# A change to a kernel

A Trainium2 kernel in raw Bass. Each change is traced through the code before it is run; then its result is given, and at the end why.

## The inputs

From the reference program:

~~~python
kernel_name = 'mk_xattn_ffn_d4_seqx_r8_8e31cc'
~~~

The reference program's inputs, by name, type and shape:

~~~text
x: float32 [32, 128, 128]
ctx_2048: float32 [32, 128, 256]
itok_Bx1_68_817: int32 [32, 1]
mask_BxS2_if0: int32 [32, 128]
mask_BxS2_ik0: int32 [32, 128]
mask_BxS2_fk1: float32 [32, 128]
L0_xattn_b: float32 [128]
L0_ffn_w1: float32 [8, 128, 512]
L0_ffn_w2: float32 [8, 512, 128]
L1_xattn_W_in: float32 [128, 128]
L1_xattn_b_in: float32 [128]
L1_xattn_g_res: float32 [128]
L1_xattn_g_init: float32 [256]
L1_ffn_attention_mask: float32 [4, 1, 512, 512]
L1_ffn_position_ids: int32 [4, 512]
L1_ffn_router_w: float32 [128, 1]
L1_ffn_router_b: float32 [1]
L1_ffn_wq: float32 [128, 128]
L1_ffn_wk: float32 [128, 128]
L1_ffn_wv: float32 [128, 128]
L1_ffn_wo: float32 [128, 128]
L1_ffn_w1: float32 [128, 512]
L1_ffn_w2: float32 [512, 128]
L1_ffn_ln1: float32 [128]
L1_ffn_ln2: float32 [128]
L2_xattn_b: float32 [1]
L2_ffn_w1: float32 [512, 128]
L2_ffn_conv_w: float32 [512, 1, 3]
L2_ffn_conv_b: float32 [512]
L2_ffn_w2: float32 [128, 512]
L3_xattn_W_src: float32 [256, 256]
L3_xattn_b_src: float32 [256]
L3_xattn_W_tgt: float32 [128, 128]
L3_xattn_b_tgt: float32 [128]
L3_xattn_W_out: float32 [128, 256]
L3_xattn_b_out: float32 [128]
L3_ffn_norm1_w: float32 [128]
L3_ffn_norm2_w: float32 [128]
L3_ffn_Wq: float32 [128, 128]
L3_ffn_Wdkv: float32 [64, 128]
L3_ffn_Wuk: float32 [128, 64]
L3_ffn_Wuv: float32 [128, 64]
L3_ffn_Wo: float32 [128, 128]
L3_ffn_ln_g: float32 [64]
L3_ffn_ln_b: float32 [64]
L3_ffn_gate_w: float32 [4, 128]
L3_ffn_gate_b: float32 [4]
L3_ffn_W1: float32 [4, 512, 128]
L3_ffn_b1: float32 [4, 512]
L3_ffn_W2: float32 [4, 128, 512]
L3_ffn_b2: float32 [4, 128]
~~~

## The kernel

This version passes the check below. Parts that the changes do not touch are left out, as marked.

~~~python
import itertools
from contextlib import ExitStack
import numpy as np
import concourse.bass as bass
from concourse import mybir
F32 = mybir.dt.float32
BF16 = mybir.dt.bfloat16
I32 = mybir.dt.int32
ALU = mybir.AluOpType
ACT = mybir.ActivationFunctionType
AX = mybir.AxisListType
B, S, D = 32, 128, 128
# ... lines 13 to 16 left out
COL_TILES = 8
LATENT = 64
TILES, PER_TILE, SLOTS = 4, 8, 16
KEPT = int(0.125 * S) - 1
RING = 4
# ... lines 22 to 29 left out
    last = max(lag for lag, _ in work)
# ... lines 31 to 38 left out
def wait_reuse(engine, signal, item, depth, per_item=1):
# ... lines 40 to 42 left out
    engine.wait_ge(semaphore, item * per_item + (begun - (depth - 1) * per_item))
class Link:
    def __init__(self, engine, signal, item, per_item):
        self.engine, self.per_item, self.n = engine, per_item, 0
        self.sem, begun = signal
# ... lines 48 to 71 left out
class Seq:
    def __init__(self, engine, signal, counts):
        self.engine, self.sem, self.counts = engine, signal, counts
# ... lines 75 to 77 left out
    def count(self, instruction):
        self.counts[self.sem] = self.counts.get(self.sem, 0) + 1
        instruction.then_inc(self.sem, 1)
    def end(self):
        self.engine.wait_ge(self.sem, self.counts[self.sem])
BIASES = ("L0", "L2", "L3")
def build(nc, t_in, out):
    with ExitStack() as ctx_:
        sems = {}
        def sem(name):
            if name not in sems:
                sems[name] = ctx_.enter_context(nc.semaphore(name))
            return sems[name]
        begun = {}
        def after(name, n=0):
            return sem(name), n + begun.get(name, 0)
# ... lines 94 to 99 left out
        ident = sb("ident", [128, 128])
# ... lines 101 to 112 left out
        ps = ctx_.enter_context(nc.psum_tensor("ps", [128, 8, 512], F32))
# ... lines 114 to 119 left out
        sel_bias = sb("sel_bias", [128, 128], BF16)
# ... lines 121 to 123 left out
        probs = sb("probs", [128, 2, 16 * 128])
        v_wide = sb("v_wide", [128, 2, COL_TILES * 82])
        pv_pick = sb("pv_pick", [128, 2, 72])
        pv = sb("pv", [128, 2, 256])
        row32 = sb("row32", [128, 2, 128])
        neg_max = sb("neg_max", [128, RING, 16])
# ... lines 130 to 132 left out
        o_sb = sb("o_sb", [128, 2, 128])
        oT = sb("oT", [128, 2, 128])
# ... lines 135 to 145 left out
        def v_tile(slot, heads, tile, i):
            at = tile * 82 + 32 * i if heads == 16 else tile * 32
            return v_wide[:, slot, at:at + 32]
        moments_taken = {}
        def moments_vector(dve, kind, stats=None, n=B, beside=None):
# ... lines 151 to 176 left out
            dve.sem_inc(sem("variance"), 1)
# ... lines 178 to 182 left out
        def table_for(act, function):
            act.wait_ge(sem("ones_set"), 1)
            at = moments_taken["table"] = moments_taken.get("table", -1) + 1
# ... lines 186 to 191 left out
        def norm(dst, b, k=None):
            return nc.vector.tensor_scalar(dst, x_all[:, b, :], mean_all[:, bass.ts(b, 1)], inv_all[:, bass.ts(b, 1)],
                                           ALU.subtract, ALU.mult)
        def measure(dve, updated, b, rows=x_all):
            dve.wait_ge(updated[0], updated[1] + b + 1)
            nc.vector.bn_stats(stats_all[:, b, :], rows[:, b, :]).then_inc(sem("measured"), 1)
        def parts_of(heads):
            dh = D // heads
            per = 32 // dh
            return dh, per, per * 128
        TURN_LAG = {True: 8, False: 6}
        def turned_max(post):
# ... lines 204 to 214 stand in the diff
            return 3 + (4 * b + (g + 2) % 4) % 3 if BANKS[L] == "ring" else 2 + g % 2
        def attention_counts(L, count, heads, post):
            once = ([] if post else ["q_row"]) + ["nm_split", "v_ready", "q_masked", "kT_ready", "nmT_ready", "weighted", "pv_ready",
                    "o_scaled", "x_updated", "nm_link", "o_link"]
            once += ["oT_ready"] if post else []
            once += ["bias_set"] if L in BIASES else []
            counts = {n: count for n in once}
            counts.update({n: raw_jobs(L) * count for n in ("max_taken", "raw_scores")})
            counts.update({n: final_jobs(L) * count for n in ("scores", "probs_ready")})
            if L == "L4":
                counts["probs_masked"] = 2 * count
            counts.update({n: count + TURN_LAG[post] - 1 for n in ("first_turned", "last_turned")})
            if L in BIASES:
                counts["early_nmT"] = 2
            return counts
        def done(engine, name, item, count, each=1):
            if isinstance(item, int):
                if item < 0:
                    return
                item = min(item, count - 1)
            engine.wait_ge(*after(name, (item + 1) * each))
        def attention_vector(dve, L, count, heads, normalise, post):
            dh, per, N = parts_of(heads)
            H2 = heads // 2
            mask_at = 0 if heads == 16 else 4
            heads_mask = hmask[:, mask_at:mask_at + per].unsqueeze(2).broadcast_to([128, per, 128])
            if normalise:
# ... lines 242 to 247 stand in the diff
                        dve.wait_ge(*after("raw_scores", b * 4 + g + 1))
                        nc.vector.tensor_reduce(neg_max[:, k, per * g:per * g + per],
                                                ps[:, raw_bank(L, b, g), 0:N].rearrange("p (h k) -> p h k", h=per),
                                                AX.X, ALU.max, negate=True).then_inc(sem("max_taken"), 1)
                    return
                dve.wait_ge(*after("raw_scores", b * 2 + (u + 1)))
                nc.vector.tensor_reduce(neg_max[:, k, H2 * u:H2 * u + H2].rearrange("p (a h) -> p a h", a=2),
                                        ps[:, 4 * u:4 * u + 2, 0:N].rearrange("p a (h k) -> p a h k", h=per),
                                        AX.X, ALU.max, negate=True).then_inc(sem("max_taken"), 1)
            def take_qT(b, k):
                dve.wait_ge(*after("first_turned", b + 1))
                if not post:
                    if b < 2:
                        dve.wait_ge(*after("early_nmT", b + 1))
                    else:
                        done(dve, "nmT_ready", b - 2, count)
                done(dve, "scores", b - RING, count, final_jobs(L))
                nc.vector.tensor_tensor(qTm[:, k, 0:N].rearrange("p (i q) -> p i q", i=per),
                                        ps[:, 6, 0:128].unsqueeze(1).broadcast_to([128, per, 128]),
                                        heads_mask, ALU.mult).then_inc(sem("q_masked"), 1)
            def take_kT(b, k):
                dve.wait_ge(*after("first_turned", b + 1))
                if normalise:
                    nc.vector.tensor_scalar(kT[:, k, :], ps[:, 6, 128:256],
                                            k_scale[:, 0 if L == "L0" else 1, bass.ts(b, 1)], None,
                                            ALU.mult).then_inc(sem("kT_ready"), 1)
                elif L == "L1":
                    nc.vector.tensor_scalar(kT[:, k, :], ps[:, 6, 128:256], 8 ** -0.5, None,
                                            ALU.mult).then_inc(sem("kT_ready"), 1)
                else:
                    nc.vector.tensor_copy(kT[:, k, :], ps[:, 6, 128:256]).then_inc(sem("kT_ready"), 1)
            def take_oT(b, k):
                dve.wait_ge(*after("first_turned", b + 7))
                nc.vector.tensor_copy(oT[:, k % 2, :], ps[:, 6, 256:384]).then_inc(sem("oT_ready"), 1)
            def take_o(b, k):
# ... lines 283 to 285 left out
                dve.wait_ge(*after("last_turned", b + 6))
# ... lines 287 to 294 left out
                nc.vector.tensor_tensor(o, got[:, :, 0:dh], inv_den[:, k % 2, 0:heads].unsqueeze(2).broadcast_to(
                    [128, heads, dh]), ALU.mult).then_inc(sem("o_scaled"), 1)
            def add_post(b, k):
                dve.wait_ge(*after("first_turned", b + 8))
                stream = {"L1": x1_tiles, "L3": x_all, "L4": z_all}[L]
                dst = stream[:, b, :]
                nc.vector.tensor_tensor(dst, dst, ps[:, 6, 384:512], ALU.add).then_inc(sem("x_updated"), 1)
                if count == B:
                    measure(dve, after("x_updated"), b, stream)
                else:
                    dve.wait_ge(*after("x_updated", b + 1))
                    nc.vector.bn_stats(stat[:, b, :], x1_tiles[:, b, :]).then_inc(sem("tile_measured"), 1)
            batches = iter(range(B))
            def pass_on():
                for b in itertools.islice(batches, 3):
                    nc.vector.scalar_tensor_tensor(x_all[:, b, :], q_all[:, b, :], keep[:, b:b + 1], x_all[:, b, :],
                                                   ALU.mult, ALU.add).then_inc(sem("ga_passed"), 1)
            def step(items):
                def at(lag, stage, *more):
# ... lines 314 to 324 stand in the diff
                if L == "L1":
                    pass_on()
                if not post:
                    at(7, lambda b, k: measure(dve, after("x_updated"), b))
            whole_steps(dve, count, 8 if post else 7, step)
        def attention_gpsimd(pool, L, count, heads, raw):
            dh, per, N = parts_of(heads)
            post = not raw
            def copy_rows(b, k):
                if L == "L0":
# ... lines 335 to 342 left out
            def split_max(b, k):
# ... lines 344 to 347 left out
                pool.wait_ge(*after("max_taken", (b + 1) * raw_jobs(L)))
                done(pool, max_turned(post), b - 2, count)
                link(nc.gpsimd.tensor_copy(spots[:, :, :, 0], nm))
                nc.gpsimd.tensor_tensor(spots[:, :, :, 1], nm, spots[:, :, :, 0], ALU.subtract
                                        ).then_inc(sem("nm_split"), 1)
                link.end()
            def copy_v(b, k):
                src = ctx_all[:, b, D:C] if raw else kv_all[:, b, D:C]
                done(pool, "weighted", b - 2, count)
                nc.gpsimd.tensor_copy(v_blocks(k % 2, heads)[:, :, 0:dh],
                                      src.rearrange("p (h d) -> p h d", h=heads)).then_inc(sem("v_ready"), 1)
            def add_o(b, k):
                pool.wait_ge(*after("o_scaled", b + 1))
                nc.gpsimd.tensor_tensor(x_all[:, b, :], x_all[:, b, :], o_sb[:, k % 2, :],
                                        ALU.add).then_inc(sem("x_updated"), 1)
            def cut(b, k, u):
                part = probs[:, k % 2, 8 * u * 128:8 * (u + 1) * 128].rearrange("p (h q) -> p h q", h=8)
                pool.wait_ge(*after("probs_ready", (b * 2 + (2 - u)) * (final_jobs(L) // 2)))
# ... lines 366 to 373 left out
            if L == "L4":
                work += [(4, lambda b, k: cut(b, k, 1))]
            steps(pool, count, work)
        def attention_scalar(act, L, count, heads, raw, post):
            dh, per, N = parts_of(heads)
            def norm_q(b, k):
                if isinstance(b, int) and b == 0:
                    act.wait_ge(sem("shift_ready"), 1 if L == "L0" else 2)
                done(act, "first_turned", b - 2, count)
                nc.scalar.activation(row32[:, k % 2, :], x_all[:, b, :], ACT.Identity, bias=shift_all[:, bass.ts(b, 1)],
                                     scale=inv_all[:, bass.ts(b, 1)]).then_inc(sem("q_row"), 1)
            def take_nmT(b, k):
                act.wait_ge(*after(max_turned(post), b + 3))
                done(act, "scores", b - RING, count, final_jobs(L))
                if L in BIASES:
                    done(act, "raw_scores", b - 2, count, raw_jobs(L))
                nc.scalar.activation(nmT[:, k, :], turned_max(post), ACT.Copy).then_inc(sem("nmT_ready"), 1)
            def take_first_biases(t, slot):
                act.wait_ge(*after(max_turned(post), t))
                nc.scalar.activation(nmT[:, slot, :], turned_max(post), ACT.Copy).then_inc(sem("early_nmT"), 1)
# ... lines 394 to 399 stand in the diff
                        nc.scalar.activation(probs[:, k % 2, N * g:N * (g + 1)], ps[:, final_bank(L, b, g), 0:N],
                                             ACT.Exp, bias=bias).then_inc(sem("probs_ready"), 1)
                    return
                act.wait_ge(*after("scores", b * 2 + (2 - u)))
                nc.scalar.activation(probs[:, k % 2, 2 * N * u:2 * N * (u + 1)].rearrange("p (a n) -> p a n", a=2),
                                     ps[:, 2:4, 0:N], ACT.Exp, bias=bias).then_inc(sem("probs_ready"), 1)
            def take_pv(b, k):
                act.wait_ge(*after("weighted", b + 1))
                done(act, "last_turned", b + (6 - 2 - 1), count + TURN_LAG[post] - 1)
                nc.scalar.activation(pv[:, k % 2, :], ps[:, 7, 0:256], ACT.Copy).then_inc(sem("pv_ready"), 1)
            def square(b, k):
                context_loaded(act, b)
                if b >= 8:
                    act.wait_ge(sem("squares"), b - 7)
                nc.scalar.activation(q_all[:, 16 + 2 * (b % 8):18 + 2 * (b % 8), :].rearrange("p a d -> p (a d)"),
                                     ctx_all[:, b, :], ACT.Square, accum_out=ctx_sq[:, b:b + 1]
                                     ).then_inc(sem("squares"), 1)
            def step(items):
# ... lines 418 to 430 stand in the diff
            table_for(act, ACT.Exp)
            whole_steps(act, count, 5, step)
        def attention_tensor(pe, L, count, heads, mask_parts, mask, post_w):
            dh, per, N = parts_of(heads)
            post = post_w is not None
            raw = not post
            def query_rows(b, k):
                return row32[:, k % 2, :] if raw else qk_tiles[:, b, 0:128] if L == "L1" else q_all[:, b, :]
            def key_rows(b):
                return ctx_all[:, b, 0:D] if raw else qk_tiles[:, b, 128:256] if L == "L1" else kv_all[:, b, 0:D]
            cut_later = L == "L4"
            four = [128, per, 128]
            def raw_free(b, g):
                if raw_jobs(L) == 4:
                    if 4 * b + g >= 3:
                        pe.wait_ge(*after("max_taken", 4 * b + g - 2))
                elif b and g % 2 == 0:
                    pe.wait_ge(*after("max_taken", (b - 1) * 2 + g // 2 + 1))
            def final_free(b, g):
                if final_jobs(L) == 4:
                    job, held = 4 * b + (g + 2) % 4, 3 if BANKS[L] == "ring" else 2
                    if job >= held:
                        pe.wait_ge(*after("probs_ready", job - held + 1))
                elif g == 0:
                    pe.wait_ge(*after("probs_ready", b * 2 + 1))
                elif g == 2:
                    done(pe, "probs_ready", b - 1, count, 2)
            def rows_of(g):
# ... lines 459 to 486 stand in the diff
                        nc.tensor.matmul(dst, kT[rows_of(g), k, :], qTm[rows_of(g), k, 0:N],
# ... lines 488 to 513 stand in the diff
                    raw_free(b, a)
                    for part in range(mask_parts):
                        for j in range(4):
                            nc.tensor.matmul(ps[32 * j:32 * j + 32, raw_bank(L, b, a), 0:N], identb[:, 32 * j:32 * j + 32],
                                             mask(k, part).unsqueeze(1).broadcast_to(four), start=part == 0, stop=False,
                                             skip_group_check=True)
            def mask_whole(b, k):
                for a in range(2):
                    raw_free(b, 2 + a)
                    for part in range(mask_parts):
                        nc.tensor.matmul(ps[:, raw_bank(L, b, 2 + a), 0:N], identb[:], mask(k, part).unsqueeze(1).broadcast_to(four),
                                         start=part == 0, stop=False, skip_group_check=True)
            G, W, deep = heads // 2, heads // 2 * (dh + 1), heads // COL_TILES
            def turns(items):
                def item(lag):
                    return items[lag] if lag in items else None
                ahead = next(iter(items.items()))
                at_one = ahead[1][0] + ahead[0] - 1
                def max_read():
                    done(pe, "nmT_ready", at_one - 3, count)
                    if L in BIASES and at_one in (1, 2):
                        pe.wait_ge(*after("early_nmT", at_one))
                early = L in BIASES and at_one < 2
                def turn_max(last):
                    if not (item(3) or early):
                        return last
                    if L in BIASES and item(1):
                        done(pe, "bias_set", item(1)[0], count)
                    if item(3):
# ... lines 543 to 590 stand in the diff
                if post:
                    done(pe, "nmT_ready", b + 2, count)
                done(pe, "o_scaled", b - 1, count)
# ... lines 594 to 600 stand in the diff
                            last = nc.tensor.matmul(ps[32 * j:32 * j + 32, 7, 128 * half:128 * half + 128],
                                                    v_tile(k % 2, heads, 4 * half + j, i),
                                                    probs[:, k % 2, 128 * h:128 * h + 128], start=i == 0,
# ... lines 604 to 611 stand in the diff
                    mask_whole(*items[2])
                if 2 in items or 4 in items:
                    halves(items.get(2), items.get(4), 1)
                if 5 in items:
                    weighted(*items[5])
                if mask_parts and 1 in items:
                    mask_strips(*items[1])
                if L == "L0" and min(items) >= 3:
                    sum_products(pe, min(items) - 3)
            whole_steps(pe, count, TURN_LAG[post], step)
# ... lines 622 to 699 left out
        def turn_rows(pe):
            def stage(b, k):
                pe.wait_ge(*after("normed", b + 1))
                wait_reuse(pe, after("rowT"), b, 2)
                nc.tensor.transpose(ps[:, k % 2, 0:128], row32[:, k % 2, :], ident[:]).then_inc(sem("turned"), 1)
            return stage
        def turn_x(pe):
            def stage(b, k):
                wait_reuse(pe, after("rowT"), b, 2)
                nc.tensor.transpose(ps[:, k % 2, 0:128], x_all[:, b, :], ident[:]).then_inc(sem("turned"), 1)
# ... lines 710 to 717 left out
        def bias_spot(c, n=1):
            bank, at = ((0, 0), (0, 128), (0, 256), (0, 384), (1, 0), (1, 128), (1, 256), (1, 384), (2, 384))[c]
            return ps[0:3, bank, at:at + 128 * n]
        def sum_products(pe, part):
            if part == 0:
                pe.wait_ge(sem("l0_weights"), 32)
                pe.wait_ge(*after("max_taken", raw_jobs("L0") * B))
# ... lines 725 to 749 left out
        def ffn0_tensor(pe):
            def multiply(b, k):
                pe.wait_ge(*after("rowT", b + 1))
                wait_reuse(pe, after("added"), b, RING)
# ... lines 754 to 827 left out
        def depool_tensor(pe):
# ... lines 829 to 833 left out
            def counts(b, k):
# ... lines 835 to 843 left out
            def total(b, k):
# ... lines 845 to 848 left out
                dst = ps[:, 2 + k % 2, 0:128]
# ... lines 850 to 853 left out
            def turn(b, k):
                pe.wait_ge(*after("normed", b + 1))
                wait_reuse(pe, after("rowT"), b, 1)
                nc.tensor.transpose(ps[:, 0, 0:128], row32[:, k % 2, :], ident[:]).then_inc(sem("turned"), 1)
            steps(pe, B, [(0, ends), (2, counts), (4, matrix), (4, turn), (5, total)])
        xd_all = q_all
        def route_vector(dve):
# ... lines 861 to 879 left out
            dve.sem_inc(sem("ga_angles"), 1)
            def weigh(b, k):
                dve.wait_ge(sem("rt_normed"), b + 1)
                wait_reuse(dve, (sem("rt_weighed"), 0), b, RING)
# ... lines 884 to 888 left out
            dve.sem_inc(sem("rt_wcol"), 1)
            wT, left, top, code = (route_row[:, 128 * i:128 * i + 128] for i in range(4))
            first, second = route_top[:, 0:8], route_top[:, 8:16]
# ... lines 892 to 903 left out
            dve.sem_inc(sem("rt_coded"), 1)
# ... lines 905 to 914 left out
        def route_tensor(pe):
            pe.wait_ge(sem("rt_wcol"), 1)
            nc.tensor.matmul(ps[0:B, 4, 0:128], wcol[:], ident[:], start=True, stop=True).then_inc(sem("rt_wT"), 1)
# ... lines 918 to 1037 left out
        def expand_tensor(pe):
            for o in range(2):
                for T in range(TILES):
                    pairs = pick_pair[:, o, 4 * T:4 * T + 4, :].rearrange("p h n -> p (h n)")
# ... lines 1042 to 1152 left out
        def bit_tensor(pe):
            def hidden(b, k):
                pe.wait_ge(*after("rowT", b + 1))
                wait_reuse(pe, after("bt_silu"), b, 2)
                dst = ps[:, 2 + k % 2, :]
# ... lines 1158 to 1200 left out
        def cross_tensor(pe):
# ... lines 1202 to 1207 left out
            def queries(b, k):
                pe.wait_ge(*after("rowT", b + 1))
                wait_reuse(pe, after("cr_q"), b, 2)
                dst = ps[:, 4 + k % 2, 0:256]
                nc.tensor.matmul(dst, onesb[0:3, :], bias_rows[:, 384:640], start=True, stop=False)
                nc.tensor.matmul(dst, rowT[:, k % 2, :], w_tgt[:], start=False, stop=True).then_inc(sem("used"), 1)
            def keys(b, k):
                pe.wait_ge(sem("cr_ctxT"), b + 1)
                wait_reuse(pe, after("cr_kv_taken"), b, 2)
                dst = ps[:, 6 + k % 2, 0:256]
# ... lines 1218 to 1227 left out
        def latent_vector(dve):
# ... lines 1229 to 1232 left out
            def query(b, k):
# ... lines 1234 to 1236 left out
                half = turned_halves[:, k, :]
# ... lines 1238 to 1263 left out
            def key(b, k):
                dve.wait_ge(sem("la_kv"), b + 1)
                wait_reuse(dve, after("la_k"), b, RING)
                half, src = turned_halves[:, k, :], ps[:, 6 + k % 2, :]
# ... lines 1268 to 1272 left out
        def latent_gpsimd(pool):
            pads_gpsimd(pool, 16)
            def query(b, k):
                pool.wait_ge(sem("la_halves"), b + 1)
                half = turned_halves[:, k, :]
                nc.gpsimd.tensor_tensor(q_all[:, b, :], half[:, 0:128], half[:, 128:256],
                                        ALU.add).then_inc(sem("la_q"), 1)
            def key(b, k):
                pool.wait_ge(sem("la_key_halves"), b + 1)
                half = turned_halves[:, k, :]
# ... lines 1283 to 1286 left out
        def latent_scalar(act):
# ... lines 1288 to 1301 left out
            def scale(b, k):
                wait_reuse(act, after("la_latent_turned"), b, 2)
                nc.scalar.activation(o_sb[:, k % 2, 0:LATENT], lat_raw[:, b, :], ACT.Identity,
                                     bias=lat_shift[:, b:b + 1], scale=lat_scale[:, b:b + 1]
                                     ).then_inc(sem("la_latent"), 1)
            def take_turned(b, k):
                act.wait_ge(sem("la_latent_turned"), b + 1)
                wait_reuse(act, after("la_kv"), b, 2)
                nc.scalar.activation(oT[0:LATENT, k % 2, :], ps[0:LATENT, 4 + k % 2, 0:128], ACT.Identity,
                                     bias=col("ln_b", LATENT), scale=col("ln_g", LATENT)).then_inc(sem("la_latentT"), 1)
# ... lines 1312 to 1360 left out
        def expert_vector(dve):
# ... lines 1362 to 1393 left out
            def combine(i, k, link, e):
# ... lines 1395 to 1397 left out
                dst = total if e == 0 else term
# ... lines 1399 to 1436 left out
        def expert_scalar(act):
            def group(i, k):
                for c in range(0, CHUNKS, 2):
# ... lines 1440 to 1442 left out
                    nc.scalar.activation(hid[:, c % 4, :], ps[:, c % 2, :], ACT.Relu,
                                         bias=b1_col[:, c:c + 1]).then_inc(sem("mo_relu_even"), 1)
# ... lines 1445 to 1521 left out
        bias, valid, any_valid = small[:, 0:B], small[:, B:2 * B], small[:, 96:128]
# ... lines 1523 to 1582 left out
        def context_loaded(engine, b):
            n = B // CTX_PARTS
            if b % n == 0:
                engine.wait_ge(sem("ctx_loaded_%d" % (b // n)), 16)
# ... lines 1587 to 1649 left out
        def route_aside(pool):
            q = Seq(pool, sem("aside_seq"), moments_taken)
            V = nc.gpsimd
            bias, valid = small[:, 128:160], small[:, 160:192]
# ... lines 1654 to 1699 left out
        phases = [
            dict(sync=prep_sync, scalar=prep_scalar, gpsimd=prep_gpsimd, vector=prep_vector),
            dict(vector=lambda e: attention_vector(e, "L0", B, 16, True, False),
                 counts=attention_counts("L0", B, 16, False),
                 gpsimd=lambda e: attention_gpsimd(e, "L0", B, 16, True),
                 scalar=lambda e: attention_scalar(e, "L0", B, 16, True, False),
                 tensor=lambda e: attention_tensor(e, "L0", B, 16, 0, None, None), sync=late_loads),
            dict(vector=ffn0_vector, scalar=ffn0_scalar, tensor=ffn0_tensor, gpsimd=ffn0_aside,
                 counts={n: B for n in ("turned", "rowT", "used", "added")}),
            dict(vector=depool_vector, scalar=depool_scalar, tensor=depool_tensor, gpsimd=depool_gpsimd,
                 counts=row_counts(added=1, link2=2, link3=1)),
            dict(vector=route_vector, scalar=route_scalar, tensor=route_tensor, gpsimd=route_aside),
            dict(vector=gather_vector, scalar=gather_scalar, tensor=gather_tensor),
            dict(vector=lambda e: attention_vector(e, "L1", TILES, 16, False, True),
                 counts=attention_counts("L1", TILES, 16, True),
                 gpsimd=lambda e: attention_gpsimd(e, "L1", TILES, 16, False),
                 scalar=lambda e: attention_scalar(e, "L1", TILES, 16, False, True),
                 tensor=lambda e: attention_tensor(e, "L1", TILES, 16, 3, tile_mask, w_o1[:])),
            dict(vector=expand_vector, scalar=expand_scalar, tensor=expand_tensor, gpsimd=expand_aside),
            dict(vector=lambda e: attention_vector(e, "L2", B, 8, True, False),
                 counts=attention_counts("L2", B, 8, False),
                 gpsimd=lambda e: attention_gpsimd(e, "L2", B, 8, True),
                 scalar=lambda e: attention_scalar(e, "L2", B, 8, True, False),
                 tensor=lambda e: attention_tensor(e, "L2", B, 8, 0, None, None)),
            dict(vector=bit_vector, scalar=bit_scalar, tensor=bit_tensor,
                 counts=row_counts(added=1, link=6, link2=5)),
            dict(vector=cross_vector, scalar=cross_scalar, tensor=cross_tensor,
                 counts=row_counts(added=1)),
            dict(vector=lambda e: attention_vector(e, "L3", B, 8, False, True),
                 counts=attention_counts("L3", B, 8, True),
                 gpsimd=lambda e: attention_gpsimd(e, "L3", B, 8, False),
                 scalar=lambda e: attention_scalar(e, "L3", B, 8, False, True),
                 tensor=lambda e: attention_tensor(e, "L3", B, 8, 0, None, w_out2[:])),
# ... lines 1733 to 1739 left out
                 tensor=lambda e: attention_tensor(e, "L4", B, 16, 1, causal_mask, w_o3[:]),
# ... lines 1741 to 1748 left out
        for at, kind, beside in ((1, "ln", None), (2, "ln", None), (3, "ln_rms", "ctx"), (4, "ln", None),
                                 (8, "ln", None), (9, "ln", None), (10, "ln", None), (12, "ln_rms6", "ln"),
                                 (14, "rms", None)):
# ... lines 1752 to 1793 left out
    row = t % 32
    sel_rows = np.stack([row // 2 == i for i in range(4)] + [(row >= 8) & (row < 11)], 1)
    hmask = np.stack([row // 8 == i for i in range(4)] + [row // 16 == i for i in range(2)], 1)
    pv_pick = np.zeros((128, 2, 72))
# ... lines 1798 to 1822 left out
    get = {k: np.asarray(v) for k, v in inputs.items()}
# ... lines 1824 to 1855 left out
~~~

## The check

Each version is built for the chip and then run in the instruction-level simulator with its race detector on. The run must end, and the outputs must be finite and agree with the reference within bounds. A version can fail by a data race, a semaphore race, a deadlock, NaN or inf, wrong values, a read of memory that it has not written, or a refusal by the build. The simulator fills memory that was never written with NaN and refuses most reads of bytes that still belong to an earlier tile.

## Change 1, to the kernel above

~~~diff
--- before.py
+++ after.py
@@ -204,11 +204,23 @@
             return bank_b[7][:, 800:928] if post else bank_b[6][:, 512:640]
         def max_turned(post):
             return "last_turned" if post else "first_turned"
-        BANKS = {'L0': 'ring', 'L1': 'pairs', 'L2': 'pairs', 'L3': 'pairs', 'L4': 'ring'}
+        BANKS = {'L0': 'ring', 'L1': 'pairs', 'L2': 'items', 'L3': 'items', 'L4': 'pairs'}
         def raw_jobs(L):
-            return 4 if BANKS[L] == "ring" else 2
+            return {"ring": 4, "pairs": 2, "banks": 2, "items": 1}[BANKS[L]]
         def final_jobs(L):
-            return 2 if BANKS[L] == "pairs" else 4
+            return {"ring": 4, "pairs": 2, "banks": 4, "items": 1}[BANKS[L]]
+        def raw_pair(b):
+            return (2 * b + 1) % 3
+        def final_pair(b):
+            return 2 * b % 3
+        def raw_at(L, b, g, heads_width):
+            if BANKS[L] == "items":
+                return 2 * raw_pair(b) + g // 2, heads_width * (g % 2)
+            return raw_bank(L, b, g), 0
+        def final_at(L, b, g, heads_width):
+            if BANKS[L] == "items":
+                return 2 * final_pair(b) + g // 2, heads_width * (g % 2)
+            return final_bank(L, b, g), 0
         def raw_bank(L, b, g):
             return (4 * b + g) % 3 if BANKS[L] == "ring" else 4 * (g // 2) + g % 2
         def final_bank(L, b, g):
@@ -242,6 +254,15 @@
                 nc.vector.scalar_tensor_tensor(shift_all[:], mean_all[:], -1.0, inv_all[:, 0:B], ALU.mult,
                                                ALU.mult).then_inc(sem("shift_ready"), 1)
             def take_max(b, k, u):
+                if raw_jobs(L) == 1:
+                    if u:
+                        dve.wait_ge(*after("raw_scores", b + 1))
+                        done(dve, "nm_split", b - RING, count)
+                        pair = 2 * raw_pair(b)
+                        nc.vector.tensor_reduce(neg_max[:, k, 0:heads].rearrange("p (a h) -> p a h", a=2),
+                                                ps[:, pair:pair + 2, 0:2 * N].rearrange("p a (h k) -> p a h k", h=2 * per),
+                                                AX.X, ALU.max, negate=True).then_inc(sem("max_taken"), 1)
+                    return
                 done(dve, "nm_split", b - RING, count)
                 if raw_jobs(L) == 4:
                     for g in (2 * u, 2 * u + 1):
@@ -314,11 +335,13 @@
                     if lag in items:
                         stage(*items[lag], *more)
                 at(2, take_max, 0)
-                at(6, take_o)
+                if not post:
+                    at(6, take_o)
                 at(1, take_qT)
                 at(1, take_kT)
                 if post:
                     at(7, take_oT)
+                    at(6, take_o)
                 if post:
                     at(8, add_post)
                 at(2, take_max, 1)
@@ -394,6 +417,12 @@
             def exps(b, k, u):
                 done(act, "weighted", b - 2, count)
                 bias = bias_col[:, BIASES.index(L), bass.ts(b, 1)] if L in BIASES else 0.0
+                if final_jobs(L) == 1:
+                    act.wait_ge(*after("scores", b + 1))
+                    pair = 2 * final_pair(b)
+                    nc.scalar.activation(probs[:, k % 2, 0:4 * N].rearrange("p (a n) -> p a n", a=2),
+                                         ps[:, pair:pair + 2, 0:2 * N], ACT.Exp, bias=bias).then_inc(sem("probs_ready"), 1)
+                    return
                 if final_jobs(L) == 4:
                     for g in (2 * u, 2 * u + 1):
                         act.wait_ge(*after("scores", b * 4 + (g + 2) % 4 + 1))
@@ -418,13 +447,14 @@
                 def at(lag, stage, *more):
                     if lag in items:
                         stage(*items[lag], *more)
-                at(4, exps, 1)
+                at(5 if final_jobs(L) == 1 else 4, exps, 1)
                 if L in BIASES and 1 in items and isinstance(items[1][0], int) and items[1][0] < 2:
                     take_first_biases(items[1][0] + 1, (items[1][0] - 2) % RING)
                 at(3, take_nmT)
                 if raw:
                     at(0, norm_q)
-                at(4, exps, 0)
+                if final_jobs(L) > 1:
+                    at(4, exps, 0)
                 at(5, take_pv)
                 if L == "L0":
                     at(0, square)
@@ -459,28 +489,21 @@
                 return slice(32 * g, 32 * g + 32)
             def halves(r_item, s_item, u):
                 v = 1 - u
-                r_groups = (2 * u, 2 * u + 1) if r_item is not None else ()
-                s_groups = (2 * v, 2 * v + 1) if s_item is not None else ()
-                if r_item is not None:
-                    b, k = r_item
-                    if u == 0:
-                        done(pe, "q_masked", b, count)
-                        done(pe, "kT_ready", b, count)
-                        if L in BIASES:
-                            if isinstance(b, int) and b < 2:
-                                pe.wait_ge(*after("early_nmT", b + 1))
-                            else:
-                                done(pe, "nmT_ready", b - 2, count)
-                    for g in r_groups:
-                        raw_free(b, g)
+                whole = BANKS[L] == "items"
+                r_groups = () if r_item is None else (u, 2 + u) if whole else (2 * u, 2 * u + 1)
+                s_groups = () if s_item is None else (v, 2 + v) if whole else (2 * v, 2 * v + 1)
                 if s_item is not None:
                     b, k = s_item
-                    if u == 0:
+                    if u == (1 if whole else 0):
                         done(pe, "nmT_ready", b, count)
                     masked_scores = mask_parts and not cut_later
                     for g in s_groups:
-                        final_free(b, g)
-                        dst = ps[:, final_bank(L, b, g), 0:N]
+                        if whole and g == 0:
+                            done(pe, "max_taken", b + 1, count)
+                        elif not whole:
+                            final_free(b, g)
+                        bank, at = final_at(L, b, g, N)
+                        dst = ps[:, bank, at:at + N]
                         for part in range(mask_parts if masked_scores else 0):
                             nc.tensor.matmul(dst, mask(k, part), identb[:].unsqueeze(1).broadcast_to(four),
                                              start=part == 0, stop=False, skip_group_check=True)
@@ -488,26 +511,41 @@
                                          start=not masked_scores, stop=False, skip_group_check=True)
                 if r_item is not None:
                     b, k = r_item
+                    if u == 0:
+                        done(pe, "q_masked", b, count)
+                        done(pe, "kT_ready", b, count)
+                        if L in BIASES:
+                            if b < 2:
+                                pe.wait_ge(*after("early_nmT", b + 1))
+                            else:
+                                done(pe, "nmT_ready", b - 2, count)
+                        if whole and b >= 4:
+                            pe.wait_ge(*after("probs_ready", b - 3))
+                    for g in () if whole else r_groups:
+                        raw_free(b, g)
                     if L in BIASES:
                         for g in r_groups:
-                            nc.tensor.matmul(ps[:, raw_bank(L, b, g), 0:N], sel_bias[rows_of(g), :],
+                            bank, at = raw_at(L, b, g, N)
+                            nc.tensor.matmul(ps[:, bank, at:at + N], sel_bias[rows_of(g), :],
                                              nmT[rows_of(g), (k + 2) % RING, :].unsqueeze(1).broadcast_to([32, per, 128]),
                                              start=True, stop=False, skip_group_check=True)
                     for i in range(per):
                         for g in r_groups:
-                            dst = ps[:, raw_bank(L, b, g), 128 * i:128 * i + 128]
+                            bank, at = raw_at(L, b, g, N)
+                            dst = ps[:, bank, at + 128 * i:at + 128 * i + 128]
                             last = nc.tensor.matmul(dst, qTm[rows_of(g), k, 128 * i:128 * i + 128], kT[rows_of(g), k, :],
                                                     start=False, stop=True, skip_group_check=True)
-                            if i == per - 1 and (raw_jobs(L) == 4 or g % 2):
+                            if i == per - 1 and (raw_jobs(L) == 4 or g == r_groups[1] and (u or not whole)):
                                 last.then_inc(sem("raw_scores"), 1)
                 if s_item is not None:
                     b, k = s_item
                     for i in range(per):
                         for g in s_groups:
-                            dst = ps[:, final_bank(L, b, g), 128 * i:128 * i + 128]
+                            bank, at = final_at(L, b, g, N)
+                            dst = ps[:, bank, at + 128 * i:at + 128 * i + 128]
                             last = nc.tensor.matmul(dst, sel_max[rows_of(g), i, :], nmT[rows_of(g), k, :], start=False,
                                                     stop=True, skip_group_check=True)
-                            if i == per - 1 and (final_jobs(L) == 4 or g % 2):
+                            if i == per - 1 and (final_jobs(L) == 4 or g == s_groups[1] and (v or not whole)):
                                 last.then_inc(sem("scores"), 1)
             def mask_strips(b, k):
                 for a in range(2):
@@ -543,48 +581,59 @@
                         done(pe, "nm_split", item(3)[0], count)
                     slot = item(3)[1] if item(3) else (at_one - 2) % RING
                     return nc.tensor.transpose(turned_max(post), nm3[:, slot, :], identb[:])
-                max_read()
-                done(pe, "o_scaled", at_one - 6, count)
-                done(pe, "pv_ready", at_one - 5, count)
-                last = turn_max(None) if post else None
-                if item(6):
-                    b, k = item(6)
-                    for half in range(2):
-                        last = nc.tensor.matmul(ps[:, 7, 256 + W * half:256 + W * half + W],
-                                                pv[:, k % 2, 128 * half:128 * half + 128],
-                                                pv_pick[:, 0 if heads == 16 else 1, 0:W], start=True, stop=True)
-                if last is None:
-                    pe.sem_inc(sem("last_turned"), 1)
+                def first_part():
+                    done(pe, "q_masked", at_one - 1, count)
+                    done(pe, "kT_ready", at_one - 1, count)
+                    if post:
+                        done(pe, "oT_ready", at_one - 7, count)
+                        done(pe, "x_updated", at_one - 8, count)
+                    else:
+                        max_read()
+                    last = None
+                    if post and item(8):
+                        b, k = item(8)
+                        done(pe, "oT_ready", b, count)
+                        last = nc.tensor.matmul(ps[:, 6, 384:512], oT[:, k % 2, :], post_w, start=True, stop=True)
+                    if post and item(7):
+                        b, k = item(7)
+                        done(pe, "o_scaled", b, count)
+                        last = nc.tensor.transpose(ps[:, 6, 256:384], o_sb[:, k % 2, :], ident[:])
+                    if item(1):
+                        b, k = item(1)
+                        if L == "L0":
+                            context_loaded(pe, b)
+                        if raw:
+                            done(pe, "q_row", b, count)
+                        nc.tensor.transpose(ps[:, 6, 0:128], query_rows(b, k), ident[:])
+                        last = nc.tensor.transpose(ps[:, 6, 128:256], key_rows(b), ident[:])
+                    if raw:
+                        last = turn_max(last)
+                    if last is None:
+                        pe.sem_inc(sem("first_turned"), 1)
+                    else:
+                        last.then_inc(sem("first_turned"), 1)
+                def last_part():
+                    if post:
+                        max_read()
+                    done(pe, "o_scaled", at_one - 6, count)
+                    done(pe, "pv_ready", at_one - 5, count)
+                    last = turn_max(None) if post else None
+                    if item(6):
+                        b, k = item(6)
+                        for half in range(2):
+                            last = nc.tensor.matmul(ps[:, 7, 256 + W * half:256 + W * half + W],
+                                                    pv[:, k % 2, 128 * half:128 * half + 128],
+                                                    pv_pick[:, 0 if heads == 16 else 1, 0:W], start=True, stop=True)
+                    if last is None:
+                        pe.sem_inc(sem("last_turned"), 1)
+                    else:
+                        last.then_inc(sem("last_turned"), 1)
+                if post:
+                    first_part()
+                    last_part()
                 else:
-                    last.then_inc(sem("last_turned"), 1)
-                done(pe, "q_masked", at_one - 1, count)
-                done(pe, "kT_ready", at_one - 1, count)
-                if post:
-                    done(pe, "oT_ready", at_one - 7, count)
-                    done(pe, "x_updated", at_one - 8, count)
-                last = None
-                if post and item(8):
-                    b, k = item(8)
-                    done(pe, "oT_ready", b, count)
-                    last = nc.tensor.matmul(ps[:, 6, 384:512], oT[:, k % 2, :], post_w, start=True, stop=True)
-                if post and item(7):
-                    b, k = item(7)
-                    done(pe, "o_scaled", b, count)
-                    last = nc.tensor.transpose(ps[:, 6, 256:384], o_sb[:, k % 2, :], ident[:])
-                if item(1):
-                    b, k = item(1)
-                    if L == "L0":
-                        context_loaded(pe, b)
-                    if raw:
-                        done(pe, "q_row", b, count)
-                    nc.tensor.transpose(ps[:, 6, 0:128], query_rows(b, k), ident[:])
-                    last = nc.tensor.transpose(ps[:, 6, 128:256], key_rows(b), ident[:])
-                if raw:
-                    last = turn_max(last)
-                if last is None:
-                    pe.sem_inc(sem("first_turned"), 1)
-                else:
-                    last.then_inc(sem("first_turned"), 1)
+                    last_part()
+                    first_part()
             def weighted(b, k):
                 done(pe, "v_ready", b, count)
                 done(pe, "pv_ready", b - 1, count)
@@ -594,7 +643,10 @@
                 ready = "probs_masked" if cut_later else "probs_ready"
                 for half in (1, 0):
                     each = 1 if cut_later else final_jobs(L) // 2
-                    pe.wait_ge(*after(ready, (b * 2 + (2 - half)) * each))
+                    if each:
+                        pe.wait_ge(*after(ready, (b * 2 + (2 - half)) * each))
+                    elif half:
+                        pe.wait_ge(*after(ready, b + 1))
                     for i in range(deep):
                         for j in range(4):
                             h = half * G + deep * j + i
@@ -604,8 +656,9 @@
                                                     stop=i == deep - 1)
                 last.then_inc(sem("weighted"), 1)
             def step(items):
-                if 2 in items or 4 in items:
-                    halves(items.get(2), items.get(4), 0)
+                second = 5 if BANKS[L] == "items" else 4
+                if 2 in items or second in items:
+                    halves(items.get(2), items.get(second), 0)
                 if any(lag in items for lag in range(1, TURN_LAG[post] + 1)):
                     turns({lag: it for lag, it in items.items() if lag})
                 if mask_parts and 2 in items:
~~~

### Trace

1. Hunks, in order.
 - BANKS: L0 stays "ring", L1 stays "pairs", L2 and L3 become "items", L4 goes from ring to pairs. New raw_pair, final_pair, raw_at, final_at over PSUM banks 0..5.
 - take_max: a one-job form reading two banks into neg_max.
 - DVE step: take_o moves after take_oT when post.
 - exps: a one-job form, at lag 5 for items.
 - halves: the final block moves before the raw waits; items groups become (u, 2+u); raw_scores and scores increments are redefined.
 - turns: split into first_part (bank 6) and last_part (bank 7); post now runs first_part first; max_read moves.
 - weighted: a wait for one final job. PE step: half 0 takes its final item at lag 5 for items.

2. Shapes for L2 and L3: heads 8, dh 16, per 2, N 256. `2 * raw_pair(b) + g // 2, heads_width * (g % 2)` gives group 1 columns 256:512 and group 3 the same columns one bank later. Each matmul stays inside one bank. Head 2g+i sits at bank g//2, column 256(g%2)+128i, so the `(a h)` output of take_max gives heads 0..7 in order. exps copies the same layout to probs 0:1024, where weighted reads 128*h. Consistent.

3. Does scores fire before all groups are written? `last.then_inc` needs `v or not whole`, so it fires in half u=0 with groups (1,3). The step calls half 0 with lag 5, while the unchanged call is `halves(items.get(2), items.get(4), 1)`. Item 0 thus gets groups (0,2) at step 4 and groups (1,3) plus the increment at step 5. All four groups precede the increment. raw_scores fires at u=1, after groups 0 and 2 at u=0. One each per item, matching `raw_jobs(L) * count` = 32.

4. Are two accumulation groups open in one bank? The Trainium skill's PSUM page says first_mm clears bits for the whole bank while keeping data. Half u=0 of raw opens groups 0 and 2 in different banks and completes both, i=0 and 1, before u=1 starts groups 1 and 3. The final groups do likewise: (0,2) complete at step b+4, (1,3) start at step b+5. Data of the finished group stays. Both L2 and L3 are in BIASES, so the raw start=True comes from the sel_bias matmul; the final one comes from `start=not masked_scores` with mask_parts 0.

5. Bank reuse. Raw pairs for b=0,1,2,3 are 1,0,2,1; final pairs are 0,2,1,0.
 - Final 0 (pair 0) at step 4 follows raw 1 (pair 0). `done(pe, "max_taken", b + 1, count)` waits for item 1's max.
 - Raw 3 (pair 1) at step 5 follows raw 0; that same wait already covers it.
 - Raw 4 (pair 0) follows final 0. `pe.wait_ge(*after("probs_ready", b - 3))` waits for value 1, item 0's exp.
 - Middle, b=17: raw pair 35%3=2, final 13 pair 26%3=2; wait 14 means item 13 is done.
 - Last: final 31 asks for item 32, clamped to 31. Its pair 2 was last read by the exp of final 28, covered because raw 31 is in pair 0 but weighted(29) at step 34 and weighted(28) at step 33 waited for probs_ready 30 and 29. Ordered.

6. Does half 0 of the final item lack an nmT wait? The wait now sits at u=1, which for item f is step f+4, earlier than u=0 at f+5. nmT slot reuse: take_nmT(f+4) waits for scores of f. qTm and kT reuse: take_qT(f+4) waits for scores of f as well, and take_kT follows it on DVE. All land after step f+5's first half.

7. Deadlock at step t for L2.
 - PE half 0 waits q_masked t-2, nmT_ready t-4, probs_ready of item t-6: all from the partners' step t-1.
 - ACT then does exps(t-5) after that half, and take_nmT(t-3) after first_turned t.
 - DVE take_qT(t-1) waits scores t-5 and nmT t-3, both available.
 - weighted(t-5) waits probs_ready t-4, produced by ACT at the start of step t.
 
 No cycle. At half 1 the max_taken wait for item t-3 is DVE's step t-1.

8. weighted: final_jobs 1 gives each=0. Half 1 waits b+1, half 0 nothing; one exp covers both. Sufficient. probs slot k%2 is held by `done(act, "weighted", b - 2, count)`.

9. The turns reorder, post. first_part writes bank 6 after q_masked and kT t-2, oT_ready t-8, x_updated t-9, which are all of DVE's bank 6 reads from step t-1. last_part writes bank 7 after nmT_ready t-4, o_scaled t-7, pv_ready t-6. DVE's take_oT needs first_turned and take_o needs last_turned, in PE's new order; item 7's o_scaled comes from DVE's previous step. For raw, max_read comes before the bank 6 transposes. Whether ACT's nmT read and DVE's take_o in bank 7 are kept apart depends on lines 287 to 294, left out and untouched.

10. L4 as pairs: raw banks 0,1,4,5, final 2,3, N 512. mask_strips(b,0) waits max_taken 2(b-1)+1, given by DVE take_max 0 after PE half 0 of that step. mask_whole waits 2b. cut waits b*2+1 then b*2+2; exps u=1 writes probs 1024:2048, just what cut(1) reads. cut_later leaves the final matmul as the starter. probs_masked stays 2 per item. Counts agree. The lines of its phase entry partly left out are not altered.

11. L0: the final block now goes ahead of the raw waits. final_free at half 0 needs probs_ready of the previous item, at half 1 up to 4b+1, given by half 0's scores. The exps that these waits need never wait for that half's raw matmuls, so the swap adds no cycle. `if b < 2` without isinstance: raw_free already compares `4 * b + g >= 3`, so b is an integer.

12. Row tiles: group 0 (rows 0:32) and group 1 (rows 32:64) now share a bank. The PSUM page warns of two row tiles writing one bank at once. In raw, turns' full-row transposes stand between the halves. In final, weighted's full-row matmuls stand between, except for item 0: step 4 has no weighted, so group 0's last matmul is followed by group 2's and then group 1's start in the same bank, with no wait. On silicon that is a possible collision. Within PE's own queue, PSUM writes land in issue order by the same page, so no value is wrong unless the checker models row-tile overlap. This remains open.

13. Weighing: counts, bank rotation, flags and waits close. The riskiest new access is raw item b overwriting the pair of final b-4, closed by the probs_ready b-3 wait; the residue is item 0's adjacent row tiles in one bank, a possible conflict only. The forecast is a pass.

Verdict before the run: it passes the check (chance of passing: 77 in 100).

### Result

The version failed with a data race.

~~~text
PsumBankConflict: PSUM bank conflict (core 0): PE WRITE(ps) and the earlier PE WRITE(ps) both use PSUM bank 2, partitions 0-31, and nothing orders them: the earlier instruction is PE instruction #2848 and engine PE is only synchronized with PE instructions through #2843. PSUM collision: two Tensor Engine matmuls from different row tiles (stationary operands at SBUF partitions 0 and 32, tiling mode 32x128) write the same PSUM bank quadrant (partitions 0-127 and 0-127) without ordering. The PE array runs different row tiles of one tiling mode concurrently; on trn2 this is NRT error 1004 (PSUM_COLLISION) at 4 or more fp32 columns per matmul and silently wrong sums at 1-2 columns.
Prior Instruction I-15664 :  PE Matmult out=[dt.float32@ps_set+1152:[[4096, 128], [1, 128]]] in=[dt.float32@kT_set:[[512, 32], [1, 128]], dt.float32@qTm_set+128:[[2048, 32], [1, 128]]] start_tensor_calc=False stop_tensor_calc=True tile_size=(32, 128) tile_position=(0, 0) 
Current Instruction I-15675 :  PE Matmult out=[dt.float32@ps_set+1280:[[4096, 128], [1, 256]]] in=[dt.bfloat16@nmT_set+16640:[[512, 32], [0, 2], [1, 128]], dt.bfloat16@sel_bias_set+4096:[[128, 32], [1, 128]]] start_tensor_calc=True stop_tensor_calc=False tile_size=(32, 128) tile_position=(32, 0) 
~~~

## Trying a fix

The current write starts group 1 of item 0 (rows 32:64): the sel_bias matmul to ps column 1280, bank 2 column 256. The prior write, #2848, is group 0's kT/qTm matmul to bank 2 column 128. raw_at puts both in bank 2, since raw_pair(0) is 1. Step 12 saw that such groups share a bank, but let the transposes in turns separate the raw halves. They carry no wait that covers #2848; PE is synchronised only through #2843. The final groups have the same slip: (0, 2) end in half 1, and (1, 3) start in the next half 0 with no wait. A repair that keeps the banks can let PE wait for the first pair's completion. One private semaphore does so, leaving the banks, raw_scores and scores as the change wants them.

~~~diff
--- before.py
+++ after.py
@@ -488,4 +488,5 @@
             def rows_of(g):
                 return slice(32 * g, 32 * g + 32)
+            row_tiles = Seq(pe, sem("row_tiles"), moments_taken)
             def halves(r_item, s_item, u):
                 v = 1 - u
@@ -498,4 +499,6 @@
                         done(pe, "nmT_ready", b, count)
                     masked_scores = mask_parts and not cut_later
+                    if whole and v:
+                        row_tiles.end()
                     for g in s_groups:
                         if whole and g == 0:
@@ -522,4 +525,6 @@
                         if whole and b >= 4:
                             pe.wait_ge(*after("probs_ready", b - 3))
+                    if whole and u:
+                        row_tiles.end()
                     for g in () if whole else r_groups:
                         raw_free(b, g)
@@ -538,4 +543,6 @@
                             if i == per - 1 and (raw_jobs(L) == 4 or g == r_groups[1] and (u or not whole)):
                                 last.then_inc(sem("raw_scores"), 1)
+                            elif whole and i == per - 1 and g == r_groups[1]:
+                                row_tiles.count(last)
                 if s_item is not None:
                     b, k = s_item
@@ -548,4 +555,6 @@
                             if i == per - 1 and (final_jobs(L) == 4 or g == s_groups[1] and (v or not whole)):
                                 last.then_inc(sem("scores"), 1)
+                            elif whole and i == per - 1 and g == s_groups[1]:
+                                row_tiles.count(last)
             def mask_strips(b, k):
                 for a in range(2):
~~~

Each first pair counts on its last matmul, group 2, i = 1, and PE waits for that count before groups 1 and 3 write. Every increment precedes its wait in PE's queue, so no cycle arises, and the count in moments_taken runs on from L2 to L3. Other handovers of a bank pass through max_taken or probs_ready. The risk left is a fault hidden behind this one, likely in the bank 7 order of L3 or in L4, and that the steps are likely, not certainly, unrolled. Chance of passing: 80 in 100.

The patched version passed the check.

The pass confirms that a completion wait between the two row-tile pairs of an item is what the check missed, and the check showed no second fault of the kind that the forecast feared; the patched version was not run on a chip. The patch cures the fault. It gives up PE's freedom to start groups 1 and 3 before groups 0 and 2 finish. The raw and final waits were not tested apart. Reading the steps as unrolled was a guess at left-out lines.

## Why change 1 failed

The rule comes from the message and the Trainium skill's PSUM page: different row tiles of one tiling mode must not write one bank quadrant unordered, and software must synchronize them.

Before the change, the "pairs" layout of L2 and L3 gave each raw group of an item its own bank. Final groups 0 and 2 shared a bank, as did 1 and 3, but the probs_ready wait for `b * 2 + 1` in final_free stood between them.

For the reported pair, full-row transposes stand between, so chip harm there is unclear. Final item 0 has no full-row matmul between its two pairs of row tiles, so by the PSUM page their writes to one bank can collide on a chip (not run).

The trace in hindsight. Step 12 reached the right place and closed it wrongly. It said "In raw, turns' full-row transposes stand between the halves" and took an intervening instruction for an order. The PSUM page asks for synchronization by software, and the check counts what PE has been synchronized with.

Listing PE's waits at half 1 would have shown the gap: none names raw_scores, and `(u or not whole)` removes half 0's increment. The new probs_ready wait stands under `if u == 0`.

The same step found final item 0's groups 0 and 1 in one bank with no wait, then argued that PSUM writes land in issue order. The PSUM page itself records error 1004, or wrong sums, for two row tiles, so that was a finding and not an open remark. The patched version closes it with the `row_tiles.end()` under `if whole and v:`.

Step 4 tested only accumulation flags for the shared bank. Step 13 said that "waits close", which was false for both the raw and the final pairs, and called the residue "a possible conflict only".

To carry over. When a change packs matmul groups from different row tiles of one tiling mode (here of 32 rows) into one PSUM bank, look for a completion wait, direct or through another engine, or an explicit drain, between the writes of every two row tiles to the same quadrant of that bank. Queue order and intervening full-row matmuls are not such a wait.
